# A change to a kernel

A Trainium2 kernel in Tile. Each change is traced through the code before it is run; then its result is given, and at the end why.

## The inputs

From the reference program:

~~~python
kernel_name = 'mk_conv_preact_d4_conv_nchw192_7a8d68'
~~~

The reference program's inputs, by name, type and shape:

~~~text
x: float32 [16, 192, 32, 32]
L0_conv_ln_w: float32 [192]
L0_conv_ln_b: float32 [192]
L0_conv_w_up: float32 [192, 768]
L0_conv_b_up: float32 [768]
L0_conv_conv_k: float32 [384, 4]
L0_conv_conv_b: float32 [384]
L0_conv_w_q: float32 [384, 384]
L0_conv_w_k: float32 [384, 384]
L0_conv_w_i: float32 [1152, 12]
L0_conv_b_i: float32 [12]
L0_conv_w_f: float32 [1152, 12]
L0_conv_b_f: float32 [12]
L0_conv_skip: float32 [384]
L0_conv_mh_w: float32 [384]
L0_conv_mh_b: float32 [384]
L0_conv_w_down: float32 [384, 192]
L0_conv_b_down: float32 [192]
L0_conv_w_lin: float32 [192, 192]
L0_conv_b_lin: float32 [192]
L0_conv_conv2_w: float32 [192, 192, 3, 3]
L0_conv_conv2_b: float32 [192]
L0_conv_bn_g: float32 [192]
L0_conv_bn_b: float32 [192]
L1_conv_preproj_w: float32 [6, 32]
L1_conv_preproj_b: float32 [6]
L1_conv_enc_w: float32 [2, 6, 3]
L1_conv_q_w: float32 [2, 6, 3]
L1_conv_k_w: float32 [2, 6, 3]
L1_conv_q_proj_w: float32 [4, 6]
L1_conv_q_proj_b: float32 [4]
L1_conv_k_proj_w: float32 [4, 6]
L1_conv_k_proj_b: float32 [4]
L1_conv_ln_gamma: float32 [4]
L1_conv_ln_beta: float32 [4]
L1_conv_raw_tau: float32 []
L1_conv_attn_gate: float32 []
L2_conv_w_off: float32 [18, 192, 3, 3]
L2_conv_b_off: float32 [18]
L2_conv_w_def: float32 [192, 1, 3, 3]
L3_conv_w_in: float32 [510, 192, 1, 1]
L3_conv_w_dw: float32 [1020, 1, 3, 3]
L3_conv_fft_w: float32 [510, 1, 1, 2, 2]
L3_conv_w_out: float32 [192, 510, 1, 1]
~~~

## The kernel

This version passes the check below. Parts that the changes do not touch are left out, as marked.

~~~python
import math
from contextlib import ExitStack
from types import SimpleNamespace
import numpy as np
import concourse.bass as bass
import concourse.tile as tile
from concourse import mybir
F32 = mybir.dt.float32
I32 = mybir.dt.int32
AF = mybir.ActivationFunctionType
ALU = mybir.AluOpType
AX = mybir.AxisListType
PSUM = bass.MemoryType.PSUM
ACT = {mybir.EngineType.Activation}
DRAM = bass.MemoryType.DRAM
HW = 1024
HS = 512
def groupstats(nc, pool, mm, cn, x):
    st = pool.tile([96, 2, 2, 6], F32, tag="gnst", name="gnst")
    mv = pool.tile([96, 2, 2], F32, tag="gnmv", name="gnmv")
    for k in range(2):
        for h in range(2):
# ... lines 23 to 28 left out
    gm = pool.tile([96, 2], F32, tag="gngm", name="gngm")
    nc.vector.tensor_copy(gm, pg[:96, 0:2])
    dd = pool.tile([96, 2], F32, tag="gndd", name="gndd")
# ... lines 32 to 38 left out
    rs = pool.tile([96, 2], F32, tag="gnrs", name="gnrs")
    nc.scalar.activation(rs, pv[:96, 0:2], AF.Ln, bias=cn.eps5[:96])
    nc.scalar.activation(rs, rs, AF.Exp, scale=-0.5)
    return gm, rs
def groupnorm(nc, pool, mm, cn, x, out):
    gm, rs = yield from groupstats(nc, pool, mm, cn, x)
    nm = pool.tile([96, 2], F32, tag="gnnm", name="gnnm")
    nc.vector.scalar_tensor_tensor(nm, gm, -1.0, rs, ALU.mult, ALU.mult)
    yield 1.5
    for k in range(2):
        xk = x[k] if len(out[k].shape) == 2 else x[k].rearrange("p (r w) -> p r w", w=32)
        nc.scalar.activation(out[k], xk, AF.Identity, bias=nm[:, k:k + 1], scale=rs[:, k:k + 1])
# ... lines 51 to 53 left out
def const_cols(nc, pool, cn, vals):
    t = pool.tile([128, len(vals)], F32, name="constcols")
    for j, (name, v) in enumerate(vals):
        nc.vector.memset(t[:, j:j + 1], v)
        setattr(cn, name, t[:, j:j + 1])
def load(nc, pool, ap, name, eng=None):
    t = pool.tile(list(ap.shape), F32, name=name)
    (eng or nc.sync).dma_start(t, ap)
    return t
def weave(streams):
    streams = [[s[2] if len(s) > 2 else 0.0, s[1], s[0]] for s in streams]
    while streams:
        s = min(streams, key=lambda s: s[0])
        try:
            s[0] += next(s[2]) / s[1]
        except StopIteration:
            streams.remove(s)
def phase_a(tc, d, ydram, stats, cn, nb):
    nc = tc.nc
    with ExitStack() as ctx:
        wp = ctx.enter_context(tc.tile_pool(name="a_w", bufs=1))
        pp = ctx.enter_context(tc.tile_pool(name="a_ps", bufs=3, space=PSUM))
        def mm(name="mm"):
            return pp.tile([128, 512], F32, tag="mm", name=name, bufs=3)
        se = pp.tile([128, 2, 2, 256], F32, tag="se", name="se", bufs=1)
        def ch(name="ch"):
            return pp.tile([128, 512], F32, tag="ch", name=name, bufs=3)
        dp = ctx.enter_context(tc.tile_pool(name="a_d", bufs=1, space=DRAM))
        gd = dp.tile([2 * nb, 4, 12, 128], F32, name="gd")
        sctx = ctx.enter_context(ExitStack())
        sp = sctx.enter_context(tc.tile_pool(name="a_s", bufs=1))
# ... lines 85 to 87 left out
        wq = wp.tile([128, 3, 384], F32, name="wq")
        nc.sync.dma_start(wq, d["w_q"].rearrange("(k p) n -> p k n", p=128))
        wk = wp.tile([128, 3, 384], F32, name="wk")
        nc.sync.dma_start(wk, d["w_k"].rearrange("(k p) n -> p k n", p=128))
        wqk = sp.tile([128, 6, 44], F32, name="wqk")
        nc.sync.dma_start(wqk, d["w_if"][0:768].rearrange("(k p) n -> p k n", p=128))
        wif = wp.tile([128, 3, 44], F32, name="wif")
        nc.sync.dma_start(wif, d["w_if"][768:1152].rearrange("(k p) n -> p k n", p=128))
        bif = load(nc, wp, d["b_if"], "bif")
        wdown = wp.tile([128, 3, 256], F32, name="wdown")
        nc.sync.dma_start(wdown, d["w_down"].rearrange("(k p) n -> p k n", p=128))
        wlin = load(nc, wp, d["w_lin"], "wlin")
        wc2 = wp.tile([128, 5, 4, 192], F32, name="wc2")
# ... lines 101 to 106 left out
        ones1 = wp.tile([12, 128], F32, name="ones1")
        nc.vector.memset(ones1, 1.0)
        ones2 = wp.tile([128, 2, 128], F32, name="ones2")
        nc.vector.memset(ones2[:, 0, :], 1.0 / 192.0)
        nc.vector.memset(ones2[:, 1, :], 1.0 / 384.0)
        def c192(n):
            return v192[:, :, V192[n]]
        def c128(n, j):
            o = V128[n] + j
            return v128[:, o:o + 1]
        bup = wp.tile([128, 6], F32, name="bup")
# ... lines 118 to 123 left out
        wup2 = wp.tile([128, 2, 768], F32, name="wup2")
        for k in range(2):
            nc.vector.tensor_scalar_mul(wup2[:, k, :], wup[:, k, :], c192("ln_w")[:, k:k + 1])
        wqT = sp.tile([128, 3, 384], F32, name="wqT")
        nc.sync.dma_start(wqT, d["w_qT"].rearrange("(k p) n -> p k n", p=128))
        wkT = sp.tile([128, 3, 384], F32, name="wkT")
        nc.sync.dma_start(wkT, d["w_kT"].rearrange("(k p) n -> p k n", p=128))
        wg = wp.tile([128, 3, 44], F32, name="wg")
# ... lines 132 to 145 left out
        p1 = ctx.enter_context(tc.tile_pool(name="a_1", bufs=1))
        p2 = ctx.enter_context(tc.tile_pool(name="a_2", bufs=2))
        def t512(name):
            return p2.tile([128, HS], F32, tag="t512", name=name, bufs=4)
        v33_ = []
        for i in range(2):
            t = p1.tile([128, 12, 33], F32, name=f"v33{i}")
            nc.vector.memset(t[:, :, 32:33], 1.0)
            v33_.append(t)
        w12 = p1.tile([76, 512], F32, name="w12")
        nc.vector.memset(w12, 0.0)
        qbd = p1.tile([128, 3, 2, 128], F32, name="qbd")
        nc.gpsimd.memset(qbd, 0.0)
        yraw_ = [p1.tile([128, 2, 16, 34], F32, name=f"yraw{i}") for i in range(2)]
        for t in yraw_:
            nc.gpsimd.memset(t, 0.0)
        yt = p1.tile([128, 4, 2, 34, 16], F32, name="yt")
        nc.gpsimd.memset(yt, 0.0)
        bn0 = p1.tile([128, nb, 2, 6], F32, name="bn0")
        bn1 = p1.tile([128, nb, 6], F32, name="bn1")
        cst = p1.tile([128, 3, 132], F32, name="cst")
        SC = 32.0 ** -0.5
        tables = "natural_log_exp_and_others"
        nc.scalar.preload_act_table_set(tables)
        def silu(*aps):
            with tc.manual_schedule(engines=ACT):
                nc.scalar.preload_act_table_set("silu_and_others")
                for ap in aps:
                    nc.scalar.activation(ap, ap, AF.Silu)
                nc.scalar.preload_act_table_set(tables)
        xs = [None] * nb
        prev = SimpleNamespace(xin=None, mc=None)
        def norm192(x):
            st = p2.tile([128, 2, 2, 6], F32, tag="gnst", name="gnst")
            mv = p2.tile([128, 2, 2], F32, tag="gnmv", name="gnmv")
# ... lines 181 to 184 left out
            def groups(name, v):
                p = mm(name)
                for k in range(2):
                    for j, r in ((0, 128), (1, 64)):
                        nc.tensor.matmul(p[:, k:k + 1], g192[:r, j, k, :], v[:r, j:j + 1],
                                         start=(j == 0), stop=(j == 1))
                return p[:, 0:2]
            gm = p2.tile([128, 2], F32, tag="gngm", name="gngm")
            nc.vector.tensor_copy(gm, groups("pgn", mv[:, :, 0]))
            dd = p2.tile([128, 2], F32, tag="gndd", name="gndd")
# ... lines 195 to 197 left out
            rs = p2.tile([128, 2], F32, tag="gnrs", name="gnrs")
# ... lines 199 to 203 left out
        def both(name, w, c0, x):
            p = [mm(name) for _ in range(2)]
            for i in range(2):
                nc.tensor.matmul(p[i], w[:, 0, c0 + i * 128:c0 + (i + 1) * 128], x[:, 0, :], start=True, stop=False)
            for i in range(2):
                r = slice(i * 64, i * 64 + 64)
                nc.tensor.matmul(p[i], w[r, 1, c0 + i * 128:c0 + (i + 1) * 128], x[r, 1, :], start=False, stop=True)
            return p
        def one(name, w, c0, x):
            p = mm(name)
            for k, r in ((0, 128), (1, 64)):
                nc.tensor.matmul(p, w[:r, k, c0:c0 + 128], x[:r, k, :], start=(k == 0), stop=(k == 1))
            return p
        def front(n, o):
            b, hf = n // 2, n % 2
            if hf == 0:
                x = p1.tile([128, 2, HW], F32, tag="x", name="x")
# ... lines 221 to 231 left out
            hn = p2.tile([128, 2, HS], F32, tag="hn", name="hn")
# ... lines 233 to 243 left out
            xin = p2.tile([128, 3, 3 + HS], F32, tag="xin", name="xin")
# ... lines 245 to 249 left out
            xa = p2.tile([128, 3, HS], F32, tag="xa", name="xa")
# ... lines 251 to 262 left out
            lin = p2.tile([128, 2, HS], F32, tag="lin", name="lin")
# ... lines 264 to 272 left out
            gt = p1.tile([44, HS], F32, tag="gt", name="gt")
# ... lines 274 to 276 left out
            gi = p1.tile([12, HS], F32, tag="gi", name="gi")
            nc.vector.tensor_copy(gi, gt[32:44, :])
            gf = gt[0:12, :]
            lf = p1.tile([12, HS], F32, tag="lf", name="lf")
# ... lines 281 to 284 left out
            m_ = p1.tile([12, 1 + HS], F32, tag="m", name="m")
# ... lines 286 to 290 left out
            mc = p2.tile([12, 1], F32, tag="mc", name="mc")
# ... lines 292 to 303 left out
            wt = p1.tile([12, 4, 128], F32, tag="lf", name="wt")
# ... lines 305 to 308 left out
            mch = p1.tile([12, 4], F32, tag="mch", name="mch")
            nc.vector.tensor_copy(mch, w1t[:, :, 0])
            nc.vector.tensor_tensor(w1t, gch, mch.unsqueeze(2).to_broadcast([12, 4, 128]), ALU.add)
            fc = p1.tile([12, 4], F32, tag="fc", name="fc")
# ... lines 313 to 315 left out
            qT = p2.tile([128, 3, HS], F32, tag="qT", name="qT")
            kT = p2.tile([128, 3, HS], F32, tag="kT", name="kT")
            for ct in range(3):
# ... lines 319 to 330 left out
                if ct == 1:
# ... lines 332 to 334 left out
                    wtm = p2.tile([128, 4, 76], F32, tag="wtm", name="wtm")
# ... lines 336 to 340 left out
                    fcb = p2.tile([128, 3, 4], F32, tag="fcb", name="fcb")
# ... lines 342 to 347 left out
        def quotients(c, num, ho):
            cs = slice(c * 128, (c + 1) * 128)
            den = p2.tile([128, 12], F32, tag="den", name="den")
# ... lines 351 to 353 left out
            mu = p2.tile([128, 12], F32, tag="mu", name="mu")
            nc.vector.tensor_reduce(mu, num[:, :, 0:32], AX.X, ALU.add)
            nc.vector.tensor_scalar_mul(mu, mu, 1.0 / 32.0)
            hc = p2.tile([128, 12, 32], F32, tag="hc", name="hc")
# ... lines 358 to 362 left out
            vr = p2.tile([128, 12], F32, tag="vr", name="vr")
# ... lines 364 to 401 left out
        def chunks(n, o):
# ... lines 403 to 406 left out
            for c in range(4):
                cs = slice(c * 128, (c + 1) * 128)
                v33 = v33_[c % 2]
                dm = p2.tile([128, 12, 128], F32, tag="dm", name="dm")
# ... lines 411 to 421 left out
                kw = p1.tile([128, 12, 32], F32, tag="kw", name="kw")
# ... lines 423 to 431 left out
                num = p2.tile([128, 12, 33], F32, tag="num", name="num")
# ... lines 433 to 437 left out
                if not (hf == 1 and c == 3):
# ... lines 439 to 444 left out
                    dc = p1.tile([128, 3, 132], F32, tag="dc", name="dc")
# ... lines 446 to 451 left out
                for ct in range(3):
# ... lines 453 to 459 left out
                    pt = p2.tile([128, 512], F32, tag="pt", name="pt")
# ... lines 461 to 472 left out
                if c == 1:
                    sz = p1.tile([128, 3, HS], F32, tag="sz", name="sz")
# ... lines 475 to 527 left out
        def fronts():
            for n in range(2 * nb):
                yield from front(n, os_[n])
        def recurrences():
            for n in range(2 * nb):
                yield from chunks(n, os_[n])
            yield 3.0
            yield from late.todo
        def convolutions():
            for b in range(nb):
                yield from conv(b)
        weave([(fronts(), 43.6), (recurrences(), 48.5, 1.02), (convolutions(), 14.5, 3.25)])
        nc.sync.dma_start(stats[0:128], bn0)
        for hf in range(2):
            nc.sync.dma_start(stats[128:192, :, hf, :], bn1[hf * 64:hf * 64 + 64])
RV = {"preproj_b": (0, 6), "gamma": (6, 4), "beta": (10, 4), "raw_tau": (14, 1), "gate": (15, 1), "ang": (16, 108)}
def angle_sin(nc, pool, out, v, n, name):
    vi = pool.tile([64, n], I32, name=name + "_i")
    vf = pool.tile([64, n], F32, name=name + "_f")
    nc.vector.tensor_copy(vi, v)
    nc.vector.tensor_copy(vf, vi)
    r = pool.tile([64, n], F32, name=name + "_r")
# ... lines 550 to 557 left out
def circuits(tc, d, cn):
    nc = tc.nc
    with tc.tile_pool(name="q_1", bufs=1) as p1, tc.tile_pool(name="q_2", bufs=4) as p2:
        ang = p1.tile([64, 108], F32, name="ang")
        o, n = RV["ang"]
        nc.sync.dma_start(ang, d["rowvec"][0:1, o:o + n].partition_broadcast(64).rearrange("q o n -> q (o n)"))
        s = p1.tile([64, 108], F32, name="q_s")
        c = p1.tile([64, 108], F32, name="q_c")
        v = p1.tile([64, 108], F32, name="q_v")
        nc.vector.tensor_scalar_mul(v, ang, 0.25 / math.pi)
        angle_sin(nc, p1, s, v, 108, "qs")
        v2 = p1.tile([64, 108], F32, name="q_v2")
# ... lines 570 to 575 left out
        def prod(a, b_, name):
            t = p1.tile([64, 36], F32, name=name)
            nc.vector.tensor_mul(t, a, b_)
            return t
# ... lines 580 to 595 left out
        nq = p1.tile([64, 36], F32, name="q_nq")
        nc.vector.tensor_scalar_mul(nq, gq, -1.0)
        nr = p1.tile([64, 36], F32, name="q_nr")
        nc.vector.tensor_scalar_mul(nr, gr, -1.0)
        def fresh(tag="st"):
            return p2.tile([64, 3, 64], F32, tag=tag, name="qst")
        def gate(st, i, g):
            hi, lo = 1 << i, 32 >> i
            sc_ = slice(g, g + 1)
            def half(x, b_, comp):
                w = x.rearrange("p c (h b l) -> p (c h) b l", h=hi, b=2)
                return w[:, comp * hi:(comp + 2) * hi, b_, :]
            new = fresh()
            tmp = p2.tile([64, 2, 64], F32, tag="tmp", name="qtmp")
# ... lines 610 to 625 left out
                def part(x, c_, t_):
                    return x.rearrange("p k (h c t l) -> p (k h) c t l", h=1 << i, c=2, t=2)[:, :, c_, t_, :]
                def keep(x):
                    return x.rearrange("p k (h c m) -> p (k h) c m", h=1 << i, c=2)[:, :, 0, :]
            else:
                def part(x, c_, t_):
                    return x.rearrange("p k (t m c) -> p k t m c", t=2, c=2)[:, :, t_, :, c_]
                def keep(x):
                    return x.rearrange("p k (m c) -> p (k m) c", c=2)[:, :, 0]
# ... lines 635 to 638 left out
        def pqc(st, which):
            for dpt in range(2):
                for i in range(6):
                    st = gate(st, i, which * 12 + dpt * 6 + i)
                for i in range(6):
                    st = cnot(st, i, (i + 1) % 6)
            return st
        st = fresh()
        nc.vector.memset(st, 0.0)
        nc.vector.tensor_copy(st[:, 1, :], cn.ident[0:64, 0:64])
        enc = pqc(st, 0)
        ekeep = p1.tile([64, 3, 64], F32, name="q_enc")
# ... lines 651 to 655 left out
def phase_b(tc, d, out, ydram, stats, cn, nb):
    nc = tc.nc
    with ExitStack() as ctx:
        wp = ctx.enter_context(tc.tile_pool(name="b_w", bufs=1))
        p1 = ctx.enter_context(tc.tile_pool(name="b_1", bufs=1))
        p2 = ctx.enter_context(tc.tile_pool(name="b_2", bufs=2))
        dp = ctx.enter_context(tc.tile_pool(name="b_d", bufs=1, space=DRAM))
        pp = ctx.enter_context(tc.tile_pool(name="b_ps", bufs=2, space=PSUM))
        def big(name):
            return pp.tile([128, 1024], F32, tag="big", name=name, bufs=2)
        def mm(name):
            return pp.tile([128, 512], F32, tag="mm", name=name, bufs=2)
        def ps(tag):
            return pp.tile([128, 512], F32, tag=tag, name=tag, bufs=1)
        def sb(tag, bufs, n=HW):
            return lambda name: p2.tile([128, n], F32, tag=tag, name=name, bufs=bufs)
        v4, e4, u4 = sb("v4", 5), sb("e4", 3), sb("u4", 3)
        u8 = sb("u8", 2, 2048)
        psit, xp, u384 = sb("psit", 2, HS), sb("xp", 3, HS), sb("u384", 2, 384)
        def pairs(name):
            return p2.tile([128, 2, 192], F32, tag="acc", name=name, bufs=5)
        def xtile(name):
            return p2.tile([96, 2, HW], F32, tag="x", name=name, bufs=2)
        v96 = load(nc, wp, d["v96"], "v96b")
        preproj = load(nc, wp, d["preproj"], "preproj")
        rv = wp.tile([128, 16], F32, name="rv")
        nc.sync.dma_start(rv, d["rowvec"][0:1, 0:16].partition_broadcast(128).rearrange("q o n -> q (o n)"))
        def row(n):
            o, m = RV[n]
            return rv[:, o:o + m]
        zsgn = load(nc, wp, d["zsgn"], "zsgn")
        projT = load(nc, wp, d["projT"], "projT")
        woff = wp.tile([96, 2, 9, 32], F32, name="woff")
        nc.sync.dma_start(woff, d["w_off"].rearrange("(k p) t n -> p k t n", p=96))
        wdef = wp.tile([128, 9, 192], F32, name="wdef")
        nc.sync.dma_start(wdef.rearrange("p t c -> p (t c)"),
                          d["w_def"].partition_broadcast(128).rearrange("q o n -> q (o n)"))
        gridb = wp.tile([128, 8, 18], F32, name="gridb")
        nc.sync.dma_start(gridb.rearrange("p t c -> p (t c)"), d["grid"])
        boff = wp.tile([128, 18], F32, name="boff")
        nc.sync.dma_start(boff, d["b_off"].partition_broadcast(128).rearrange("q n o -> q (n o)"))
        nc.vector.tensor_tensor(gridb, gridb, boff.unsqueeze(1).to_broadcast([128, 8, 18]), ALU.add)
        wdw = wp.tile([128, 24, 4], F32, name="wdw")
# ... lines 699 to 704 left out
        wout = wp.tile([128, 2, 2, 192], F32, name="wout")
        nc.sync.dma_start(wout, d["w_out"])
        win = wp.tile([96, 2, 512], F32, name="win")
        nc.sync.dma_start(win, d["w_in"].rearrange("(k p) a n -> p k (a n)", p=96))
        fft = wp.tile([128, 4, 2, 2], F32, name="fft")
# ... lines 710 to 712 left out
        for w in range(2):
            nc.tensor.matmul(pa[:, w * 4:w * 4 + 4], zsgn, projT[:, w, :], start=True, stop=True)
        amat = wp.tile([128, 2, 52], F32, name="amat")
        nc.vector.memset(amat, 0.0)
        nc.vector.tensor_copy(amat[:, :, 20:24], pa[:, 0:8].rearrange("p (a b) -> p a b", a=2))
        projb = load(nc, wp, d["projb"], "projb")
        tw = wp.tile([128, 8], F32, name="tauw")
        raw = row("raw_tau")
        nc.vector.scalar_tensor_tensor(tw[:, 0:1], raw, -1.0, raw, ALU.mult, ALU.min)
        nc.scalar.activation(tw[:, 1:2], tw[:, 0:1], AF.Exp)
        nc.vector.tensor_scalar_add(tw[:, 2:3], tw[:, 1:2], 1.0)
        nc.scalar.activation(tw[:, 3:4], tw[:, 2:3], AF.Ln)
        nc.vector.tensor_scalar(tw[:, 4:5], tw[:, 2:3], -1.0, 1e-30, ALU.add, ALU.max)
        nc.vector.reciprocal(tw[:, 4:5], tw[:, 4:5])
        nc.vector.tensor_mul(tw[:, 3:4], tw[:, 3:4], tw[:, 4:5])
        nc.vector.tensor_scalar(tw[:, 5:6], tw[:, 2:3], 1.0, None, ALU.is_equal)
        nc.vector.tensor_add(tw[:, 3:4], tw[:, 3:4], tw[:, 5:6])
        nc.vector.tensor_mul(tw[:, 3:4], tw[:, 3:4], tw[:, 1:2])
        nc.vector.tensor_scalar_max(tw[:, 6:7], raw, 0.0)
        nc.vector.tensor_add(tw[:, 3:4], tw[:, 3:4], tw[:, 6:7])
        rtau = wp.tile([128, 2], F32, name="rtau")
# ... lines 734 to 738 left out
        bn = wp.tile([96, 2, 2], F32, name="bnmv")
        bsc = wp.tile([96, 2], F32, name="bnsc")
        bsh = wp.tile([96, 2], F32, name="bnsh")
        for k in range(2):
            nc.vector.bn_aggr(bn[:, k, :], bnst[:, k, :, :, :].rearrange("p b h s -> p (b h s)"))
        nc.scalar.activation(bsc, bn[:, :, 1], AF.Ln, bias=cn.eps5[:96])
        nc.scalar.activation(bsc, bsc, AF.Exp, scale=-0.5)
        nc.vector.tensor_mul(bsc, bsc, v96[:, :, V96["bn_g"]])
        nc.vector.tensor_mul(bsh, bn[:, :, 0], bsc)
        nc.vector.tensor_sub(bsh, v96[:, :, V96["bn_b"]], bsh)
        xpad = p1.tile([96, 2, 34, 34], F32, name="xpad")
        nc.gpsimd.memset(xpad, 0.0)
        pad = p1.tile([128, 2, 4, 34 * 16], F32, name="pad")
        nc.gpsimd.memset(pad, 0.0)
        vo = [p1.tile([128, 8, 96], F32, name=f"vo{i}") for i in range(3)]
        for t in vo:
            nc.vector.memset(t[:, :, 32:64], 1.0)
        qp, kp = (p1.tile([128, 8, 70], F32, name=name) for name in ("qp", "kp"))
        kt_, qt_ = ([p1.tile([128, HW], F32, name=f"{name}{i}") for i in range(2)] for name in ("kt", "qt"))
        for t in [qp, kp] + kt_ + qt_:
            nc.gpsimd.memset(t, 0.0)
        for o in (0, 64):
            nc.vector.memset(qp[:, :, o + 4:o + 5], 1.0)
            nc.vector.memset(kp[:, :, o + 5:o + 6], 1.0)
        zero = e4("zero")
        nc.vector.memset(zero[:35, 0:768], 0.0)
        xg = []
        for i in range(2):
            t = dp.tile([1156, 768], F32, name=f"xg{i}")
# ... lines 768 to 770 left out
        xnd = dp.tile([nb, 192, HW], F32, name="xnd")
        mxd = dp.tile([nb * 3, 2, 8 * 128], F32, name="mxd")
        x1d, x2d, x3d = (dp.tile([nb, 192, HW], F32, name=f"x{i}d") for i in range(1, 4))
        def rows(ap):
            return ap.rearrange("p (r w) -> p r w", w=32)
        left = [SimpleNamespace() for _ in range(nb)]
        done = [nb] + [0] * 5
        g = SimpleNamespace(**locals())
        def stream(i, work):
            for b in range(nb):
                assert done[i] > b
                yield from work(g, b, left[b])
                done[i + 1] = b + 1
        nc.scalar.preload_act_table_set("natural_log_exp_and_others")
        weave([(stream(0, vectors), 87.0), (attention(g), 205.8, 1.27), (offsets(g), 140.5, 2.53),
               (gathers(g), 120.0, 2.91), (stream(3, layer3), 136.9, 3.96)])
def vectors(g, b, left):
    nc, cn, p1, p2, d = g.nc, g.cn, g.p1, g.p2, g.d
    big, mm, v4, row = g.big, g.mm, g.v4, g.row
    x = [v4("xb")[:96] for _ in range(2)]
    xn = [v4("y")[:96] for _ in range(2)]
# ... lines 792 to 795 left out
    for k in range(2):
        nc.scalar.activation(xn[k], xn[k], AF.Identity, bias=g.bsh[:, k:k + 1], scale=g.bsc[:, k:k + 1])
        nc.vector.scalar_tensor_tensor(xn[k], xn[k], 0.01, xn[k], ALU.mult, ALU.max)
        xc = x[k].rearrange("p (n c) -> p c n", c=2)
        nc.vector.tensor_add(xc, xc, xn[k].rearrange("p (c n) -> p c n", c=2))
# ... lines 801 to 805 left out
    pq = mm("pqub")
    for tt in range(8):
        for k in range(2):
            nc.tensor.matmul(pq[:, (tt * 2 + k) * 18:(tt * 2 + k) * 18 + 18],
                             xn[k][:, tt * 128:(tt + 1) * 128], g.preproj, start=True, stop=True)
    yield 10.0
    t1, t2 = v4("vec1"), v4("vec2")
# ... lines 813 to 815 left out
    mu = p1.tile([128, 48], F32, tag="xqm", name="xqm")
    nc.vector.tensor_reduce(mu, xq, AX.X, ALU.add)
    nc.vector.tensor_scalar_mul(mu, mu, 1.0 / 6.0)
    nc.vector.tensor_tensor(xq, xq, mu.unsqueeze(2).to_broadcast([128, 48, 6]), ALU.subtract)
    sq = t2[:, 0:288].rearrange("p (n q) -> p n q", q=6)
    nc.vector.tensor_mul(sq, xq, xq)
    sd = p1.tile([128, 48], F32, tag="xqd", name="xqd")
    nc.vector.tensor_reduce(sd, sq, AX.X, ALU.add)
    nc.vector.tensor_scalar(sd, sd, 1.0 / 5.0, 1e-30, ALU.mult, ALU.max)
    nc.scalar.activation(sd, sd, AF.Ln)
    nc.scalar.activation(sd, sd, AF.Exp, scale=0.5)
    nc.vector.tensor_scalar_add(sd, sd, 1e-6)
    nc.vector.reciprocal(sd, sd)
# ... lines 829 to 831 left out
    with g.tc.manual_schedule(engines=ACT):
        nc.scalar.preload_act_table_set("silu_and_others")
        nc.scalar.activation(xq, xq, AF.Tanh)
        nc.vector.scalar_tensor_tensor(sq, xq, -1.0, xq, ALU.mult, ALU.max)
        nc.scalar.activation(csv[:, :, 1], xq.rearrange("p n q -> p (n q)"), AF.Sin, scale=math.pi / 2)
        nc.scalar.activation(csv[:, :, 0], sq.rearrange("p n q -> p (n q)"), AF.Sin, scale=-math.pi / 2,
                             bias=cn.hpi)
        nc.scalar.preload_act_table_set("natural_log_exp_and_others")
# ... lines 840 to 848 left out
    zr = p1.tile([128, HS], F32, tag="zr", name="zr")
    k8v = k8.rearrange("p (t h) g a -> p t h g a", h=6)
    def products(pr):
        psi = v4("psi").rearrange("p (t h a b) -> p t h a b", t=8, h=2, a=8)
        for hh in range(2):
            nc.vector.tensor_tensor(psi[:, :, hh],
                                    k8v[:, :, pr * 2 + hh, 0, :].unsqueeze(3).to_broadcast([128, 8, 8, 8]),
                                    k8v[:, :, pr * 2 + hh, 1, :].unsqueeze(2).to_broadcast([128, 8, 8, 8]), ALU.mult)
        return psi.rearrange("p t h a b -> p t (h a b)")
    psi = products(0)
    for pr in range(3):
        ps = []
        for hf in range(2):
            pt = mm("ppsi")
            for j in range(4):
                nc.tensor.transpose(pt[:, j * 128:(j + 1) * 128], psi[:, hf * 4 + j, :], cn.ident)
            ps.append(g.psit("psiT"))
            nc.scalar.activation(ps[hf], pt, AF.Identity)
            yield 2.0
        prob = {}
        for w in range(2):
            for hf in range(2):
                pc = big("pcirc")
                for hh in range(2):
                    r = slice(hh * 64, hh * 64 + 64)
                    nc.tensor.matmul(pc[:, hh * HS:(hh + 1) * HS], cn.lqk[r, w, :], ps[hf][r, :], start=True, stop=True)
                prob[w, hf] = v4("prob")
                nc.scalar.activation(prob[w, hf], pc, AF.Square)
                yield 2.0
        pz = mm("pz")
        for hh in range(2):
            o = 20 - (pr * 2 + hh) * 4
            for w in range(2):
                for hf in range(2):
# ... lines 883 to 885 left out
        yield 3.0
        if pr < 2:
            psi = products(pr + 1)
        if pr == 0:
            nc.scalar.activation(zr, pz, AF.Identity, bias=g.projb)
        else:
            nc.vector.tensor_tensor(zr, zr, pz, ALU.add)
        yield 1.0
    pzt = mm("pzt")
    for j in range(4):
        nc.tensor.transpose(pzt[:, j * 128:(j + 1) * 128], zr[:, j * 128:(j + 1) * 128], cn.ident)
    qk = p2.tile([128, 8, 2, 6, 4], F32, tag="qk", name="qk")
    for w in range(2):
        nc.scalar.activation(qk.rearrange("p (f j) w h d -> p f j w (h d)", f=2)[:, :, :, w, :],
                             pzt.rearrange("p (j w f c) -> p w f j c", j=4, w=2, f=2)[:, w, :, :, 0:24], AF.Identity)
    qf = qk.rearrange("p t w h d -> p (t w h) d")
    m4 = p1.tile([128, 96], F32, tag="m4", name="m4")
    nc.vector.tensor_reduce(m4, qf, AX.X, ALU.add)
    nc.vector.tensor_scalar_mul(m4, m4, 0.25)
    nc.vector.tensor_tensor(qf, qf, m4.unsqueeze(2).to_broadcast([128, 96, 4]), ALU.subtract)
    s4 = t2[:, 0:384].rearrange("p (n d) -> p n d", d=4)
    nc.vector.tensor_mul(s4, qf, qf)
    nc.vector.tensor_reduce(m4, s4, AX.X, ALU.add)
    nc.scalar.activation(m4, m4, AF.Ln, scale=0.25, bias=cn.eps5)
    nc.scalar.activation(m4, m4, AF.Exp, scale=-0.5)
    nc.vector.tensor_tensor(qf, qf, m4.unsqueeze(2).to_broadcast([128, 96, 4]), ALU.mult)
    nc.vector.tensor_tensor(qf, qf, row("gamma").unsqueeze(1).to_broadcast([128, 96, 4]), ALU.mult)
    nc.vector.tensor_tensor(qf, qf, row("beta").unsqueeze(1).to_broadcast([128, 96, 4]), ALU.add)
    kn = t2[:, 0:192].rearrange("p (t h d) -> p t h d", t=8, h=6)
    nc.vector.tensor_mul(kn, qk[:, :, 1], qk[:, :, 1])
    kr = p2.tile([128, 8, 6], F32, tag="kr", name="kr")
    nc.vector.tensor_reduce(kr, kn, AX.X, ALU.add)
    nc.vector.tensor_scalar_mul(kr, kr, g.rtau[:, 1:2])
    left.qk, left.kr = qk, kr
    yield 4.0
def attention(g):
    nc, cn, p2 = g.nc, g.cn, g.p2
    big, e4, row, left = g.big, g.e4, g.row, g.left
    pairs = [(b, pr) for b in range(g.nb) for pr in range(3)]
    def rows_of(src, dst):
        pt = big("paug")
        for j in range(8):
            nc.tensor.transpose(pt[:70, j * 128:(j + 1) * 128], src[:, j, :], cn.ident)
        nc.scalar.activation(dst[:70], pt[:70], AF.Identity)
    def largest(i):
        b, pr = pairs[i]
        assert g.done[1] > b
        qk, kr, vo = left[b].qk, left[b].kr, g.vo[pr]
        qp, kp, kT, qT = g.qp, g.kp, g.kt_[i % 2], g.qt_[i % 2]
        xn = g.v4("xn")[:64]
        nc.sync.dma_start(xn, g.xnd[b, pr * 64:pr * 64 + 64, :])
        for hh in range(2):
            h, o = pr * 2 + hh, hh * 64
            nc.vector.tensor_copy(qp[:, :, o:o + 4], qk[:, :, 0, h, :])
            nc.vector.tensor_scalar_mul(kp[:, :, o:o + 4], qk[:, :, 1, h, :], g.rtau[:, 0:1])
            nc.vector.tensor_copy(kp[:, :, o + 4], kr[:, :, h])
        yield 2.0
        rows_of(kp, kT)
        rows_of(qp, qT)
        yield 3.0
        pv = g.mm("pv").rearrange("p (t h e) -> p t h e", t=8, h=2)
        for tt in range(8):
            nc.tensor.transpose(pv[:, tt].rearrange("p h e -> p (h e)"), xn[:, tt * 128:(tt + 1) * 128],
                                cn.ident[:64, :64])
        for hh in range(2):
            nc.scalar.activation(vo[:, :, hh * 64:hh * 64 + 32], pv[:, :, hh, :], AF.Copy, scale=row("gate"))
        yield 2.0
        mx = p2.tile([128, 8, 2, 2], F32, tag="mx", name="mx")
        for tt in range(8):
            for hf in range(2):
                pm = big("pmax").rearrange("p (h s) -> p h s", h=2)
                for hh in range(2):
                    r = slice(hh * 64, hh * 64 + 64)
                    nc.tensor.matmul(pm[:, hh, :], qT[r, tt * 128:(tt + 1) * 128], kT[r, hf * HS:(hf + 1) * HS],
                                     start=True, stop=True)
                nc.vector.tensor_reduce(mx[:, tt, hf, :], pm, AX.X, ALU.max, negate=True)
                yield 1.2
        mq = p2.tile([128, 16], F32, tag="mq", name="mq")
        nc.vector.tensor_tensor(mq.rearrange("p (h t) -> p t h", h=2), mx[:, :, 0, :], mx[:, :, 1, :], ALU.min)
        pm = g.mm("pmq")
        nc.tensor.transpose(pm[:16, 0:128], mq, cn.ident)
        mr = p2.tile([16, 128], F32, tag="mr", name="mr")
        nc.scalar.activation(mr, pm[:16, 0:128], AF.Identity)
        nc.sync.dma_start(g.mxd[i].rearrange("h (t n) -> (h t) n", t=8), mr)
        for hh in range(2):
            nc.sync.dma_start(qT[hh * 64 + 5:hh * 64 + 6, :], g.mxd[i, hh:hh + 1, :])
        yield 1.0
    todo = SimpleNamespace(sums=lambda: None, ends=iter(()))
    def values(i):
        b, pr = pairs[i]
        kT, qT, vo = g.kt_[i % 2], g.qt_[i % 2], g.vo[pr]
        for hf in range(2):
            s = slice(hf * HS, (hf + 1) * HS)
            po = []
            def weigh(tt, pe, po=po):
                if tt == 0:
                    po.append(g.ps("pav"))
                for hh in range(2):
                    nc.tensor.matmul(po[0][hh * 64:hh * 64 + 64], vo[:, tt, hh * 32:hh * 32 + 64],
                                     pe[:, hh * HS:(hh + 1) * HS], start=(tt == 0), stop=(tt == 7))
            last = None
            for tt in range(8):
                ps = big("pscore")
                for hh in range(2):
                    r = slice(hh * 64, hh * 64 + 64)
                    nc.tensor.matmul(ps[:, hh * HS:(hh + 1) * HS], kT[r, tt * 128:(tt + 1) * 128], qT[r, s],
                                     start=True, stop=True)
                pe = e4("pexp")
                nc.scalar.activation(pe, ps, AF.Exp)
                yield 1.2
                if tt == 0:
                    todo.sums()
                else:
                    weigh(*last)
                    if tt == 1:
                        yield from todo.ends
                last = tt, pe
                yield 1.2
            pc = p2.tile([128, HS], F32, tag="pavc", name="pavc", bufs=1)
            rd = p2.tile([128, HS], F32, tag="rd", name="rd", bufs=1)
            parts = [(slice(0, 32), slice(32, 64)), (slice(96, 128), slice(64, 96))]
            def sums(last=last, weigh=weigh, po=po, pc=pc, rd=rd):
                weigh(*last)
                nc.scalar.activation(pc, po[0], AF.Identity)
                for num, den in parts:
                    nc.scalar.activation(rd[num, :], pc[den], AF.Ln)
                    nc.scalar.activation(rd[num, :], rd[num, :], AF.Exp, scale=-1.0)
            def ends(hf=hf, s=s, pc=pc, rd=rd):
                if pr + hf == 0:
                    left[b].x = g.xtile("att")
                att = left[b].x
                for hh, (num, den) in enumerate(parts):
                    h = pr * 2 + hh
                    nc.vector.tensor_tensor(att[(h % 3) * 32:(h % 3) * 32 + 32, h // 3, s], pc[num], rd[num, :],
                                            ALU.mult)
                yield 1.0
                if pr + hf == 3:
                    for k in range(2):
                        x1 = g.v4("x1")[:96]
                        nc.sync.dma_start(x1, g.x1d[b, k * 96:k * 96 + 96, :])
                        nc.vector.tensor_add(att[:, k, :], att[:, k, :], x1)
                        nc.sync.dma_start(g.x2d[b, k * 96:k * 96 + 96, :], att[:, k, :])
                        yield 1.5
                    g.done[2] = b + 1
            todo.sums, todo.ends = sums, ends()
# ... lines 1031 to 1041 left out
def offsets(g):
    for b in range(g.nb):
        assert g.done[2] > b and g.done[3] + 2 > b
        spent = 0.0
        for cost in layer2_offsets(g, b, g.left[b]):
            spent += cost
            yield cost
        g.done[5] = b + 1
        while spent < 140.0:
            spent += 1.0
            yield 1.0
def gathers(g):
    late = SimpleNamespace(tail=iter(()))
    for b in range(g.nb):
        assert g.done[5] > b
        yield from layer2_gathers(g, b, g.left[b], late)
    yield from late.tail
def layer2_offsets(g, b, left):
    nc, cn, p1, p2, mm = g.nc, g.cn, g.p1, g.p2, g.mm
    xpad, x = g.xpad, left.x
    xg = g.xg[b % 2]
    norm = groupnorm(nc, p2, mm, cn, [x[:, k, :] for k in range(2)],
# ... lines 1064 to 1066 left out
    def table(xt, cr, u, t0, n, q):
        dst = bass.AP(tensor=xg.tensor, offset=xg.offset + (u + 128 * t0 + q) * 768 + cr * 192,
                      ap=[[768, 128 - q], [128 * 768, n], [1, 192]])
        nc.sync.dma_start(dst, xt[q:])
    flat = xpad.rearrange("p k r w -> p k (r w)")
    for t2 in range(5):
        n = min(2, 9 - t2 * 2)
        pv = mm("pxt")
        for j in range(n):
            o = 4 + (t2 * 2 + j) * 128
            for k in range(2):
                nc.tensor.transpose(pv[:, (j * 2 + k) * 96:(j * 2 + k) * 96 + 96], flat[:, k, o:o + 128],
                                    cn.ident[:96, :96])
        xt = g.pairs("xt")
        nc.scalar.activation(xt[:, 0:n, :], pv[:, 0:n * 192].rearrange("p (t c) -> p t c", t=n), AF.Identity)
        for cr, sh in enumerate((0, 1, 34, 35)):
            if sh > 4 and t2 == 0:
# ... lines 1084 to 1098 left out
    ot = g.xp("ot")
    nc.scalar.activation(ot, po, AF.Identity)
    yield 2.0
    pf = mm("poff")
    for j in range(4):
        nc.tensor.transpose(pf[:, j * 128:(j + 1) * 128], ot[:, j * 128:(j + 1) * 128], cn.ident)
    yield 4.0
    n = 144
    pos = p1.tile([128, n], F32, tag="pos", name="pos")
# ... lines 1108 to 1110 left out
    nc.vector.tensor_tensor(posv, pfv[:, 1, :, :, 0:18], posv, ALU.add)
    nc.vector.tensor_scalar(pos, pos, -1.0, 32.0, ALU.max, ALU.min)
    fi = p1.tile([128, n], I32, tag="fi", name="fi")
    nc.vector.tensor_copy(fi, pos)
    fl = p1.tile([128, n], F32, tag="fl", name="fl")
    nc.vector.tensor_copy(fl, fi)
    t1 = p1.tile([128, n], F32, tag="t1", name="t1")
# ... lines 1118 to 1122 left out
    iv = p1.tile([128, n // 2], F32, tag="iv", name="iv")
    nc.vector.scalar_tensor_tensor(iv, flv[:, :, 0], 34.0, flv[:, :, 1], ALU.mult, ALU.add)
    ix = p2.tile([128, n // 2], I32, tag="ix", name="ix")
    nc.vector.tensor_scalar_add(ix, iv, 35.0)
    w4 = p2.tile([128, 4, n // 2], F32, tag="w4", name="w4")
    pv_ = pos.rearrange("p (n c) -> p n c", c=2)
    qv_ = t1.rearrange("p (n c) -> p n c", c=2)
    for cr in range(4):
        nc.vector.tensor_mul(w4[:, cr, :], (pv_ if cr // 2 else qv_)[:, :, 0], (pv_ if cr % 2 else qv_)[:, :, 1])
    left.ix, left.w4 = ix, w4
    yield 6.0
def layer2_gathers(g, b, left, late):
    nc, cn, p2, mm = g.nc, g.cn, g.p2, g.mm
    xg, ix, w4 = g.xg[b % 2], left.ix, left.w4
    taps = [(block, t) for block in range(4) for t in range(9)]
    def read(n):
        block, t = taps[n]
        part = []
        for j in range(2):
            c = (block * 2 + j) * 9 + t
            gt = p2.tile([128, 768], F32, tag="gt", name="gt", bufs=6)
            nc.gpsimd.indirect_dma_start(out=gt, out_offset=None, in_=xg,
                                         in_offset=bass.IndirectOffsetOnAxis(ap=ix[:, c:c + 1], axis=0))
            part.append((j, gt, c))
        return part
    def first(part):
        acc = g.pairs("acc")
        for j, gt, c in part:
            nc.scalar.activation(acc[:, j, :], gt[:, 0:192], AF.Copy, scale=w4[:, 0, c:c + 1])
        return acc
    def tail(block, po):
        df = g.u384("df")
        nc.scalar.activation(df, po[:, 0:384], AF.Identity)
        s = slice(block * 256, block * 256 + 256)
        x = g.xp("x2")[:96].rearrange("p (k s) -> p k s", k=2)
        nc.sync.dma_start(x, g.x2d[b, :, s].rearrange("(k p) s -> p k s", p=96))
        yield 1.0
        pt = mm("pdt")[:96].rearrange("p (k s) -> p k s", k=2)
        for k in range(2):
            for j in range(2):
                nc.tensor.transpose(pt[:, k, j * 128:(j + 1) * 128],
                                    df[:, j * 192 + k * 96:j * 192 + k * 96 + 96], cn.ident)
        yield 1.0
        nc.vector.tensor_add(x, x, pt)
# ... lines 1167 to 1191 left out
def layer3(g, b, left):
    nc, cn, p2 = g.nc, g.cn, g.p2
# ... lines 1194 to 1212 left out
    nm = p2.tile([96, 2], F32, tag="gnnm", name="gnnm")
# ... lines 1214 to 1263 left out
            def step(ab, v, dy, out, add, act=False):
                o = ((ab * 2 + gt) * 2 + eo) * 3 + dy
                src, w = g.pad[:, ab, v, dy * 16:dy * 16 + HS], g.wdw[:, o, (1, 2, 0, 3)[v]:(1, 2, 0, 3)[v] + 1]
                if act:
                    nc.scalar.activation(out, src, AF.Copy, scale=w)
                else:
                    nc.vector.scalar_tensor_tensor(out, src, w, add, ALU.mult, ALU.add)
# ... lines 1271 to 1292 left out
    def total(m, s, po):
        xo = g.xp("xo")[:96]
        nc.sync.dma_start(xo, g.x3d[b, m * 96:m * 96 + 96, s])
        xc = xo.rearrange("p (n c) -> p c n", c=2)
        nc.vector.tensor_add(xc, xc, po[:96].rearrange("p (c n) -> p c n", c=2))
        nc.sync.dma_start(g.out[b, m * 96:m * 96 + 96, s], xo)
    for m in range(2):
        for hf in range(2):
# ... lines 1301 to 1308 left out
def network(tc, d, out, nb):
    nc = tc.nc
    with ExitStack() as ctx:
        cp = ctx.enter_context(tc.tile_pool(name="c_1", bufs=1))
        dp = ctx.enter_context(tc.tile_pool(name="c_d", bufs=1, space=DRAM))
        cn = SimpleNamespace()
        cn.ident = load(nc, cp, d["ident"], "ident")
        cn.g6 = load(nc, cp, d["g6"], "g6")
        const_cols(nc, cp, cn, [("eps5", 1e-5), ("one", 1.0), ("lnsc", -0.5 * math.log(32.0)), ("hpi", math.pi / 2)])
        cn.lqk = cp.tile([128, 2, 128], F32, name="lqk")
        ydram = dp.tile([nb, 192, 2, HS], F32, name="ydram")
        stats = dp.tile([192, nb, 2, 6], F32, name="stats")
# ... lines 1321 to 1323 left out
def pack(inp):
# ... lines 1325 to 1332 left out
    def parts(v):
        v = v[last]
        return v.reshape(2, 128, *v.shape[1:]).swapaxes(0, 1)
# ... lines 1336 to 1338 left out
    def c128(v):
        return v.reshape(-1, 128).T
# ... lines 1341 to 1370 left out
    pb[:, :, 0:24] = np.tile(np.stack([L1["q_proj_b"], L1["k_proj_b"]])[:, None], (1, 2, 6))
# ... lines 1372 to 1414 left out
def kernel(**inputs):
    import concourse.bacc as bacc
    from concourse.bass_utils import run_bass_kernel_spmd
    arrays = pack(inputs)
    nb = arrays["x"].shape[0]
    nc = bacc.Bacc("TRN2", target_bir_lowering=False, num_devices=1)
    d = {k: nc.dram_tensor(k + "_in", v.shape, F32, kind="ExternalInput").ap() for k, v in arrays.items()}
    out = nc.dram_tensor("out", [nb, 192, HW], F32, kind="ExternalOutput").ap()
    with tile.TileContext(nc) as tc:
        network(tc, d, out, nb)
    r = run_bass_kernel_spmd(nc, [{k + "_in": v for k, v in arrays.items()}], core_ids=[0])
    return r.results[0]["out"].reshape(nb, 192, 32, 32)
~~~

## The check

Each version is built for the chip and then run in the instruction-level simulator with its race detector on. The run must end, and the outputs must be finite and agree with the reference within bounds. A version can fail by a data race, a semaphore race, a deadlock, NaN or inf, wrong values, a read of memory that it has not written, or a refusal by the build. The simulator fills memory that was never written with NaN and refuses most reads of bytes that still belong to an earlier tile. Tile gives a tile its slot at its first write; tiles of one tag take their slots in the order in which the code first writes them, while other ready work may be reordered; a deadlock over slots is found when the kernel is built. The race detector takes semaphore waits and drains, with what follows from them, as order. Queue order serves between TensorE's matmuls and transposes, except in the row-tile case below; on another engine it does not order a compute instruction's write after an earlier compute instruction's read, whatever the distance. It also counts as data races, when nothing orders them, two engines on one PSUM bank and 32-partition quadrant, reads included; two matmuls from different row tiles of one tiling mode into one bank and quadrant; and two Pool instructions in which different Q7 cores both read or both write the same 16 partitions, the cores being counted from each operand's start partition. A wait on an engine's compute instruction covers its earlier compute instructions. Most reads of SBUF or PSUM bytes last written under another tensor's name are refused, padding included.

## Change 1, to the kernel above

~~~diff
--- before.py
+++ after.py
@@ -750,13 +750,14 @@
         nc.gpsimd.memset(xpad, 0.0)
         pad = p1.tile([128, 2, 4, 34 * 16], F32, name="pad")
         nc.gpsimd.memset(pad, 0.0)
-        vo = [p1.tile([128, 8, 96], F32, name=f"vo{i}") for i in range(3)]
+        vo = [p1.tile([128, 8, 96], F32, name=f"vo{i}") for i in range(2)]
         for t in vo:
             nc.vector.memset(t[:, :, 32:64], 1.0)
         qp, kp = (p1.tile([128, 8, 70], F32, name=name) for name in ("qp", "kp"))
         kt_, qt_ = ([p1.tile([128, HW], F32, name=f"{name}{i}") for i in range(2)] for name in ("kt", "qt"))
         for t in [qp, kp] + kt_ + qt_:
             nc.gpsimd.memset(t, 0.0)
+        kd = p1.tile([128, HS], F32, name="kd")
         for o in (0, 64):
             nc.vector.memset(qp[:, :, o + 4:o + 5], 1.0)
             nc.vector.memset(kp[:, :, o + 5:o + 6], 1.0)
@@ -930,7 +931,7 @@
     def largest(i):
         b, pr = pairs[i]
         assert g.done[1] > b
-        qk, kr, vo = left[b].qk, left[b].kr, g.vo[pr]
+        qk, kr, vo = left[b].qk, left[b].kr, g.vo[i % 2]
         qp, kp, kT, qT = g.qp, g.kp, g.kt_[i % 2], g.qt_[i % 2]
         xn = g.v4("xn")[:64]
         nc.sync.dma_start(xn, g.xnd[b, pr * 64:pr * 64 + 64, :])
@@ -941,6 +942,7 @@
             nc.vector.tensor_copy(kp[:, :, o + 4], kr[:, :, h])
         yield 2.0
         rows_of(kp, kT)
+        nc.gpsimd.tensor_sub(g.kd[:70], kT[:70, HS:], kT[:70, :HS])
         rows_of(qp, qT)
         yield 3.0
         pv = g.mm("pv").rearrange("p (t h e) -> p t h e", t=8, h=2)
@@ -950,22 +952,28 @@
         for hh in range(2):
             nc.scalar.activation(vo[:, :, hh * 64:hh * 64 + 32], pv[:, :, hh, :], AF.Copy, scale=row("gate"))
         yield 2.0
-        mx = p2.tile([128, 8, 2, 2], F32, tag="mx", name="mx")
+        mx = p2.tile([128, 2, 8], F32, tag="mx", name="mx")
         for tt in range(8):
-            for hf in range(2):
-                pm = big("pmax").rearrange("p (h s) -> p h s", h=2)
+            pd, pm = None, None
+            for src in (g.kd, kT):
+                pm = big("pmax")
                 for hh in range(2):
                     r = slice(hh * 64, hh * 64 + 64)
-                    nc.tensor.matmul(pm[:, hh, :], qT[r, tt * 128:(tt + 1) * 128], kT[r, hf * HS:(hf + 1) * HS],
+                    nc.tensor.matmul(pm[:, hh * HS:(hh + 1) * HS], qT[r, tt * 128:(tt + 1) * 128], src[r, 0:HS],
                                      start=True, stop=True)
-                nc.vector.tensor_reduce(mx[:, tt, hf, :], pm, AX.X, ALU.max, negate=True)
-                yield 1.2
-        mq = p2.tile([128, 16], F32, tag="mq", name="mq")
-        nc.vector.tensor_tensor(mq.rearrange("p (h t) -> p t h", h=2), mx[:, :, 0, :], mx[:, :, 1, :], ALU.min)
+                if pd is None:
+                    pd, up = pm, e4("up")
+                    nc.scalar.activation(up, pd, AF.Relu)
+                    yield 1.2
+            for hh in range(2):
+                s = slice(hh * HS, (hh + 1) * HS)
+                nc.vector.tensor_tensor_reduce(up[:, s], pm[:, s], up[:, s], 1.0, -3e38, ALU.add, ALU.max,
+                                               mx[:, hh, tt:tt + 1])
+            yield 1.2
         pm = g.mm("pmq")
-        nc.tensor.transpose(pm[:16, 0:128], mq, cn.ident)
+        nc.tensor.transpose(pm[:16, 0:128], mx.rearrange("p h t -> p (h t)"), cn.ident)
         mr = p2.tile([16, 128], F32, tag="mr", name="mr")
-        nc.scalar.activation(mr, pm[:16, 0:128], AF.Identity)
+        nc.scalar.activation(mr, pm[:16, 0:128], AF.Identity, scale=-1.0)
         nc.sync.dma_start(g.mxd[i].rearrange("h (t n) -> (h t) n", t=8), mr)
         for hh in range(2):
             nc.sync.dma_start(qT[hh * 64 + 5:hh * 64 + 6, :], g.mxd[i, hh:hh + 1, :])
@@ -973,7 +981,7 @@
     todo = SimpleNamespace(sums=lambda: None, ends=iter(()))
     def values(i):
         b, pr = pairs[i]
-        kT, qT, vo = g.kt_[i % 2], g.qt_[i % 2], g.vo[pr]
+        kT, qT, vo = g.kt_[i % 2], g.qt_[i % 2], g.vo[i % 2]
         for hf in range(2):
             s = slice(hf * HS, (hf + 1) * HS)
             po = []
~~~

### Trace

1. The hunks, in order.
- Hunk 1: `vo` goes from 3 tiles to 2 in pool `b_1`, and a new tile `kd` [128, 512] F32 is allocated in the same pool.
- Hunk 2: `largest` picks `g.vo[i % 2]` in place of `g.vo[pr]`.
- Hunk 3: a new Pool instruction, `tensor_sub(g.kd[:70], kT[:70, HS:], kT[:70, :HS])`.
- Hunk 4: `mx` becomes [128, 2, 8]. Each `tt` takes two `big("pmax")` tiles, with moving operands `kd` and `kT`, and one `e4("up")`. A Relu and two `tensor_tensor_reduce` replace the reduces. `mq` is gone, and `mr` gets `scale=-1.0`.
- Hunk 5: `values` picks `g.vo[i % 2]`.

2. The intended arithmetic. With a = q·k[0:512] and b = q·k[512:1024], `pd` holds b − a, `up` = relu(b − a), and `pm + up` = max(a, b). The max over the 512 columns is then the max over all 1024 keys. The old code produced min(−max a, −max b) = −max, and the new `scale=-1.0` on `mr` gives the same sign. The layout `mx[:, hh, tt]` flattened as `(h t)` matches the old `mq` order `(h t)` and the store `"h (t n) -> (h t) n"`. Up to rounding in b − a, the algebra holds.

3. Is `g.kd` reachable? `kd` is a local of `phase_b` defined before `g = SimpleNamespace(**locals())`, so the name resolves.

4. Who writes `kd`? The zeroing loop is `for t in [qp, kp] + kt_ + qt_: nc.gpsimd.memset(t, 0.0)`. `kd` is allocated on the line after that loop and is not in its list. The name is new with this diff, so no unprinted line refers to it. The only writer is `tensor_sub(g.kd[:70], ...)`, which covers partitions 0 to 69, columns 0 to 511. Partitions 70 to 127 of `kd` have no writer under that name.

5. Who reads `kd`? The matmul has moving operand `src[r, 0:HS]` with `r = slice(hh * 64, hh * 64 + 64)`. First trip, i = 0, tt = 0, src = `g.kd`:
- hh = 0 reads `kd[0:64, 0:512]`, all written by the subtraction.
- hh = 1 reads `kd[64:128, 0:512]`. Partitions 64 to 69 are written, and partitions 70 to 127, 58 of them, are not.
The middle trip tt = 4 and the last, tt = 7, read the same range, as does every later i, since the subtraction never goes past partition 69.

6. Does anything make rows 70 to 127 harmless? In the old code the moving operand was `kT[r, ...]`, whose rows 70 to 127 come from the `kt_` memset, because `rows_of` writes only `dst[:70]`. That memset is what made the 64-row contraction safe, and `kd` has no counterpart. The stationary side `qT[64:128]` is zero in rows 70 to 127, but the matmul still reads the 58 rows of `kd`. Those bytes were either never written or were last written under a tile of an earlier pool. Pool `b_1` opens inside `phase_b`, and the pools of `phase_a` and `circuits` are scoped to their own functions. The calls sit in lines 1321 to 1323, which are left out. If the bytes belong to an earlier name, the read is refused. If they were never written, the check also names that as a failure, and the value is NaN. Either way the fault begins at the read of unwritten partitions, on the first pair and on every schedule.

7. Is the Pool instruction legal and free of races? All three operands are in SBUF, start at partition 0 and span 70 partitions, so core k handles partitions 16k to 16k+15 for each operand. The earlier Pool access to `kT` is the full memset from partition 0, with the same core mapping. The indirect gathers on the Pool queue touch `gt`, `ix` and `xg`, not `kd`. The read of `kT` after the ScalarE write in `rows_of`, and the next write of `kd` after the previous pair's matmuls, are tile dependencies that get semaphores. No race shows here.

8. PSUM banks. `big` is [128, 1024] F32, which is 4 KiB per partition or two banks. Row tile 0 writes columns 0 to 511 and row tile 64 writes columns 512 to 1023, so the row tiles land in different banks. ScalarE reads only `pd` and VectorE reads only the second tile, and two live tiles occupy different banks.

9. Slots. `big` has `bufs=2`. `pd` is released after the Relu, which needs an `e4` slot. `pm` is released after the two reduces, and no yield lies between its allocation and its readers. `up` is held across one yield. `e4` has `bufs=3`: `values` holds `last`'s `pe` and the new `pe`, and `up` makes three. That fits exactly. It would block if another stream held an `e4` tile at the same time. The interleave of `largest` and `values` (lines 1031 to 1041) and most of `layer3` are left out, so a build deadlock is possible but cannot be shown.

10. The two `vo` tiles. `todo.sums` defers the last `weigh` of pair i, which reads `vo[i % 2][:, 7]`, to tt = 0 of `values(i + 1)`. `largest(i + 2)` writes the same tile. If that write is traced before the deferred `weigh`, pair i gets the values of pair i + 2. In `largest` the write comes after yields of 2.0 and 3.0, while in `values` `sums` comes after 1.2. The deciding driver is left out, so this remains an open risk of wrong values, and it would surface later than step 6 in any case.

11. The new VectorE instruction. `tensor_tensor_reduce` takes one PSUM input, `pm[:, s]`, and one SBUF input, `up[:, s]`. The Trainium skill, PSUM page, allows at most one tensor input from PSUM, which is met. The output is in place over exactly the same range, and the accumulator output is [128, 1] F32. The Trainium skill does not say what the argument order is, so a refusal by the build is not shown. All 16 columns of `mx` are written before the transpose reads them.

12. Space and removed blocks. `kd` adds 2048 bytes per partition, one `vo` frees 3072, and `mq` is gone, so the total falls. Besides those on `mq`, which is gone, the removed reduces and the min carried only tile dependencies on `pm` and `mx`. The new readers of those tiles carry them now.

13. Ranking. The certain fault is the matmul's read of `kd[70:128]` at i = 0, tt = 0, hh = 1. It comes before any use of the shared `vo` could go wrong. A slot deadlock or a builder refusal would come earlier, but both rest on unseen matter. The forecast is a failure on the read of unwritten or foreign memory, with NaN as the alternative report if those bytes are fresh and the read is let through.

Verdict before the run: it reads memory that it has not written, or goes out of bounds (chance of passing: 3 in 100).

### Result

The version read memory that it had not written, or went out of bounds.

~~~text
RuntimeError: Attempt to read data for sbuf tensor kd_20671 (id: 2416) accessed memory that's potentially conflicting with
  - yt_826 (line 162, 
~~~

## Trying a fix

Steps 4 to 6 found it: `kd_20671` is read where only a tile of `phase_a`, `yt_826` (line 162; the message is cut there), last wrote. A repair must supply zeros in partitions 70 to 127, as the memset loop does for `kt_`; `kd` therefore joins that list.

~~~diff
--- before.py
+++ after.py
@@ -756,7 +756,7 @@
         qp, kp = (p1.tile([128, 8, 70], F32, name=name) for name in ("qp", "kp"))
         kt_, qt_ = ([p1.tile([128, HW], F32, name=f"{name}{i}") for i in range(2)] for name in ("kt", "qt"))
-        for t in [qp, kp] + kt_ + qt_:
+        kd = p1.tile([128, HS], F32, name="kd")
+        for t in [qp, kp, kd] + kt_ + qt_:
             nc.gpsimd.memset(t, 0.0)
-        kd = p1.tile([128, HS], F32, name="kd")
         for o in (0, 64):
             nc.vector.memset(qp[:, :, o + 4:o + 5], 1.0)
~~~

The memset writes all 128 partitions of `kd`; each subtraction renews only 0 to 69, so every matmul reads `kd`'s own bytes and zeros. Both Pool writes start at partition 0, so the cores agree, and no space is added. The build already got past slots and signatures. What remains is the shared `vo`: a `largest` traced before the deferred `weigh` would give wrong values, which is possible but less likely. Chance of passing: 85 in 100.

The patched version passed the check.

The run confirms the zeroed `kd`; the patched version was not run on a chip. The patch cures the fault and keeps the whole change. Subtracting over all 128 partitions of `kT`, zero from 70 up, should also serve; that was not run. "must supply zeros" is too strict: any finite values written to partitions 70 to 127 of `kd` would do, since they meet zero rows of `qT`. "where only a tile of `phase_a`" is too strong: the read also covers partitions 64 to 69, which `kd` had written, and the message is cut after `yt_826`, so it may name further tiles. The forecast on `vo` guessed at left-out lines 1031 to 1041.

## Why change 1 failed

The deciding rule comes from the check: most reads of bytes last written under another tensor's name are refused, padding included. The same 64-row read of `kT` in the passing kernel was protected by `nc.gpsimd.memset(t, 0.0)` over `kt_`; `kd` stood outside that loop.

On a chip (not run) the stale rows meet zero rows of `qT`. Finite leftovers would add nothing, while an inf or NaN pattern would spoil its column of `pd` and could spoil the maxima; what those bytes hold is not settled by the printed code.

The trace in hindsight. Steps 4 to 6 decided it, and they hold. The result settles step 6's either-or: bytes in the range belonged to an earlier tile, so the read was refused before any NaN was reported. The run reached simulation, so the build deadlock of step 9 and the builder refusal of step 11 did not occur. The patched version keeps the two `vo` tiles, so the sharing of step 10 gave values within bounds in the simulator. Steps 6, 9 and 10 rested on left-out lines and said so.

To carry over. When a new tile replaces a zero-padded tile as an operand, compare the bytes its writers cover with the bytes the instruction reads, for a matmul the whole partition slice it contracts over, and check that the rest of what is read is written too, by a memset of its own or by a wider writer.
